# A change to a kernel

A Trainium2 kernel in Tile. Each change is traced through the code before it is run; then its result is given, and at the end why.

## The inputs

From the reference program:

~~~python
kernel_name = 'mk_recurrent_d1_jaxref_r4_34a3f0'
~~~

The reference program's inputs, by name, type and shape:

~~~text
L0_attn_x: float32 [4, 2048, 256]
L0_attn_Wq: float32 [256, 256]
L0_attn_bq: float32 [256]
L0_attn_Wk: float32 [256, 256]
L0_attn_bk: float32 [256]
L0_attn_Wv: float32 [256, 256]
L0_attn_bv: float32 [256]
L0_attn_gamma: float32 [1]
L0_ffn_w_gate: float32 [704, 256]
L0_ffn_w_up: float32 [704, 256]
L0_ffn_w_down: float32 [256, 704]
~~~

## The kernel

This version passes the check below. Lines that stand in the diff are not repeated here, as marked.

~~~python
from contextlib import ExitStack
import concourse.bass as bass
import concourse.tile as tile
from concourse import mybir
from concourse.masks import make_identity
from concourse._compat import with_exitstack
F32 = mybir.dt.float32
BF16 = mybir.dt.bfloat16
F16 = mybir.dt.float16
AF = mybir.ActivationFunctionType
ALU = mybir.AluOpType
AX = mybir.AxisListType
LN_EPS = 1e-5
ATT_EPS = 1e-6
MIN_SCALE = 1e-12
BLK = 16
F16_EXPONENT = 0x7C00
DOWN = 1.0 - 2.0**-24
@with_exitstack
def kernel_body(
    ctx: ExitStack,
    tc: tile.TileContext,
    x: bass.AP,
    wq: bass.AP,
    bq: bass.AP,
    wk: bass.AP,
    bk: bass.AP,
    wv: bass.AP,
    bv: bass.AP,
    gamma: bass.AP,
    w_gate: bass.AP,
    w_up: bass.AP,
    w_down: bass.AP,
    out: bass.AP,
):
    nc = tc.nc
    B, C, L = x.shape
    FF = w_gate.shape[0]
    P = 128
# ... lines 40 to 86 stand in the diff
    nc.gpsimd.memset(ones, 1.0)
    ones16 = const.tile([P, P], BF16, tag="ones16", name="ones16")
    nc.gpsimd.memset(ones16, 1.0)
    rows16 = []
    for i in range(2):
# ... lines 92 to 360 stand in the diff
            for k in range(KC):
# ... lines 362 to 367 stand in the diff
            nc.vector.scalar_tensor_tensor(
                G1[:, c, :], r_b, bqk_col[:, i : i + 1], ps[:, c, :], ALU.mult, ALU.add
            )
# ... lines 371 to 388 stand in the diff
            row = slice(32 * i, 32 * i + 1)
            m16 = alg.tile([P, L], BF16, tag="m16", name=f"m16_{b}_{i}", bufs=2)
            nc.vector.tensor_copy(m16, m_b)
# ... lines 392 to 454 stand in the diff
    'L0_attn_bq',
    'L0_attn_Wk',
    'L0_attn_bk',
    'L0_attn_Wv',
    'L0_attn_bv',
    'L0_attn_gamma',
    'L0_ffn_w_gate',
    'L0_ffn_w_up',
    'L0_ffn_w_down',
]
_OUTS = [((4, 2048, 256), 'float32')]
def kernel(**inputs):
    import numpy as _np
    import concourse.bacc as _bacc
    import concourse.tile as _tile
    from concourse import mybir as _mybir
    from concourse.bass_utils import run_bass_kernel_spmd as _run
    nc = _bacc.Bacc("TRN2", target_bir_lowering=False, num_devices=1)
    arrays, args = {}, []
    for name in _INS:
        a = _np.ascontiguousarray(inputs[name])
        arrays[f"in_{name}_dram"] = a
        args.append(nc.dram_tensor(f"in_{name}_dram", a.shape, _mybir.dt.from_np(a.dtype), kind="ExternalInput").ap())
    for i, (shape, dtype) in enumerate(_OUTS):
        dt = _mybir.dt.from_np(_np.dtype(dtype))
        args.append(nc.dram_tensor(f"out_{i}_dram", shape, dt, kind="ExternalOutput").ap())
    with _tile.TileContext(nc) as tc:
        kernel_body(tc, *args)
    r = _run(nc, [arrays], core_ids=[0])
    got = tuple(r.results[0][f"out_{i}_dram"] for i in range(len(_OUTS)))
    return got[0]
~~~

## The check

Each version is built for the chip and then run in the instruction-level simulator with its race detector on. The run must end, and the outputs must be finite and agree with the reference within bounds. A version can fail by a data race, a semaphore race, a deadlock, NaN or inf, wrong values, a read of memory that it has not written, or a refusal by the build. The simulator fills memory that was never written with NaN and refuses most reads of bytes that still belong to an earlier tile. Tile gives a tile its slot at its first write; tiles of one tag take their slots in the order in which the code first writes them, while other ready work may be reordered; a deadlock over slots is found when the kernel is built.

## Change 1, to the kernel above

~~~diff
--- before.py
+++ after.py
@@ -40,47 +40,65 @@
     T = 2
     GT = T * P
     NG = C // GT
+    N = B * NG
     KC = L // P
     NB = FF // 64
     NIC = (FF + P - 1) // P
+    HF = T * FF
     first_row = [min(ic * P, FF - P) for ic in range(NIC)]
+    I32 = mybir.dt.int32
+    U16 = mybir.dt.uint16
+    ctx.enter_context(tc.manual_schedule())
     const = ctx.enter_context(tc.tile_pool(name="const", bufs=1))
-    wide = ctx.enter_context(tc.tile_pool(name="wide", bufs=2))
     small = ctx.enter_context(tc.tile_pool(name="small", bufs=3))
-    roll = ctx.enter_context(tc.tile_pool(name="roll", bufs=NG + 3))
-    xin = ctx.enter_context(tc.tile_pool(name="xin", bufs=2 * NG))
+    tok = ctx.enter_context(tc.tile_pool(name="tok", bufs=1))
+    alg = ctx.enter_context(tc.tile_pool(name="alg", bufs=1))
     ps_tp = ctx.enter_context(tc.tile_pool(name="ps_tp", bufs=2, space=bass.MemoryType.PSUM))
     ps_gu = ctx.enter_context(tc.tile_pool(name="ps_gu", bufs=2, space=bass.MemoryType.PSUM))
     ps_od = ctx.enter_context(tc.tile_pool(name="ps_od", bufs=3, space=bass.MemoryType.PSUM))
     ps_gr = ctx.enter_context(tc.tile_pool(name="ps_gr", bufs=1, space=bass.MemoryType.PSUM))
-    setup_ctx = ExitStack()
-    setup = setup_ctx.enter_context(tc.tile_pool(name="setup", bufs=1))
-    def group_of(t: bass.AP, b: int, g: int) -> bass.AP:
+    def group_of(t: bass.AP, n: int) -> bass.AP:
+        b, g = divmod(n, NG)
         return t[b, g * GT : (g + 1) * GT, :].rearrange("(p t) d -> p t d", t=T)
     x_sb = {}
-    def load_x(b: int):
-        for g in range(NG):
-            xt = xin.tile([P, T, L], F32, tag="x", name=f"x_{b}_{g}")
-            nc.sync.dma_start(xt, group_of(x, b, g))
-            x_sb[b, g] = xt
+    def load_x(n: int):
+        if n < N:
+            xt = tok.tile([P, T, L], F32, tag="x", name=f"x_{n}", bufs=15)
+            nc.sync.dma_start(xt, group_of(x, n))
+            x_sb[n] = xt
+    chunks = [(j0, min(4, NB - j0)) for j0 in range(0, NB, 4)]
+    wgu_n = []
     load_x(0)
-    wgu_n = setup.tile([P, NB, L], F32, tag="wgu_n", name="wgu_n")
-    nc.scalar.dma_start(wgu_n[0:64], w_gate.rearrange("(j p) k -> p j k", p=64))
-    nc.scalar.dma_start(wgu_n[64:128], w_up.rearrange("(j p) k -> p j k", p=64))
-    wd_n = setup.tile([P, KC, FF], F32, tag="wd_n", name="wd_n")
-    nc.scalar.dma_start(wd_n, w_down.rearrange("(t p) i -> p t i", p=P))
+    for j0, nb in chunks:
+        w = tok.tile([P, HF], F32, tag="h", name=f"wgu_n{j0}", bufs=4)
+        rows = slice(j0 * 64, (j0 + nb) * 64)
+        for p0, part, queue in ((0, w_gate, nc.scalar), (64, w_up, nc.sync)):
+            queue.dma_start(
+                w[p0 : p0 + 64, 0 : nb * L].rearrange("p (j k) -> p j k", k=L),
+                part[rows, :].rearrange("(j p) k -> p j k", p=64),
+            )
+        wgu_n.append(w)
+    load_x(1)
+    load_x(2)
+    wd_n = tok.tile([P, HF], F32, tag="h", name="wd_n", bufs=4)
+    nc.sync.dma_start(
+        wd_n.rearrange("p (t i) -> p t i", t=KC), w_down.rearrange("(t p) i -> p t i", p=P)
+    )
+    load_x(3)
     wqk_n = const.tile([P, 2, KC, L], F32, tag="wqk_n", name="wqk_n")
-    nc.scalar.dma_start(wqk_n[:, 0], wq.rearrange("(t p) k -> p t k", p=P))
-    nc.scalar.dma_start(wqk_n[:, 1], wk.rearrange("(t p) k -> p t k", p=P))
+    nc.sync.dma_start(wqk_n[:, 0], wq.rearrange("(t p) k -> p t k", p=P))
+    nc.sync.dma_start(wqk_n[:, 1], wk.rearrange("(t p) k -> p t k", p=P))
+    load_x(4)
     wv_sb = const.tile([P, KC, L], F32, tag="wv", name="wv_sb")
-    nc.scalar.dma_start(wv_sb, wv.rearrange("(t p) k -> p t k", p=P))
+    nc.sync.dma_start(wv_sb, wv.rearrange("(t p) k -> p t k", p=P))
     bqk_col = const.tile([P, 2 * KC], F32, tag="bqk", name="bqk_col")
-    nc.scalar.dma_start(bqk_col[:, 0:KC], bq.rearrange("(c p) -> p c", p=P))
-    nc.scalar.dma_start(bqk_col[:, KC:], bk.rearrange("(c p) -> p c", p=P))
+    nc.sync.dma_start(bqk_col[:, 0:KC], bq.rearrange("(c p) -> p c", p=P))
+    nc.sync.dma_start(bqk_col[:, KC:], bk.rearrange("(c p) -> p c", p=P))
     bv_col = const.tile([P, KC], F32, tag="bv", name="bv_col")
-    nc.scalar.dma_start(bv_col, bv.rearrange("(c p) -> p c", p=P))
+    nc.sync.dma_start(bv_col, bv.rearrange("(c p) -> p c", p=P))
     gam = const.tile([P, 1], F32, tag="gam", name="gam")
-    nc.scalar.dma_start(gam, gamma.partition_broadcast(P))
+    nc.sync.dma_start(gam, gamma.partition_broadcast(P))
+    load_x(5)
     ident = const.tile([P, P], F32, tag="ident", name="ident")
     make_identity(nc, ident)
     ones = const.tile([P, P], F32, tag="ones", name="ones")
@@ -92,269 +110,301 @@
         r16 = const.tile([P, L], BF16, tag=f"rows{i}", name=f"rows{i}")
         nc.gpsimd.memset(r16, 0.0)
         rows16.append(r16)
-    def per_block(t: bass.AP, n: int) -> bass.AP:
-        return t.unsqueeze(2).to_broadcast([P, n, BLK])
-    def blocks(t: bass.AP) -> bass.AP:
-        return t.rearrange("p (n k) -> p n k", k=BLK)
-    def quantize(src: bass.AP, F: int, nm: str) -> bass.AP:
-        n = F // BLK
+    xns = []
+    for i in range(5):
+        xn = const.tile([P, T, L + 1], F32, tag=f"xn{i}", name=f"xn{i}")
+        nc.gpsimd.memset(xn[:, :, L : L + 1], 1.0)
+        xns.append(xn)
+    nc.scalar.activation(small.tile([P, 1], F32, tag="warm", name="warm"), ones[:, 0:1], AF.Silu)
+    def scaled(src: bass.AP, F: int, kind: str, nm: str):
+        n, a = F // BLK, src.shape[1]
+        most = {"x": T * L, "h": HF}[kind]
         groups = src.rearrange("p a (n k) -> p a n k", k=BLK)
-        sc = small.tile([P, n], F32, tag="sc", name=f"sc_{nm}")
+        sc = small.tile([P, most // BLK], F32, tag=f"sc{kind}", name=f"sc_{nm}")[:, 0:n]
         nc.vector.tensor_reduce(sc, groups, AX.X, ALU.max, apply_absolute_value=True)
         nc.vector.tensor_scalar(sc, sc, 1.0 / 6.0, MIN_SCALE, ALU.mult, ALU.max)
-        inv = small.tile([P, n], F32, tag="half", name=f"inv_{nm}")
+        inv = small.tile([P, most // BLK], F32, tag=f"inv{kind}", name=f"inv_{nm}", bufs=1)[:, 0:n]
         nc.vector.reciprocal(inv, sc)
         nc.vector.tensor_scalar(inv, inv, DOWN, None, ALU.mult)
-        y = wide.tile([P, F], F32, tag="ab", name=f"y_{nm}")
-        a = src.shape[1]
+        y = tok.tile([P, most], F32, tag=f"y{kind}", name=f"y_{nm}", bufs=3 if kind == "h" else 2)[:, 0:F]
         nc.vector.tensor_tensor(
             y.rearrange("p (a n k) -> p a n k", a=a, k=BLK),
             groups,
             inv.rearrange("p (a n) -> p a n", a=a).unsqueeze(3).to_broadcast([P, a, n // a, BLK]),
             ALU.mult,
         )
-        t = wide.tile([P, F], F16, tag="sg", name=f"t_{nm}")
+        t = tok.tile([P, most], F16, tag=f"t{kind}", name=f"t_{nm}", bufs=2)[:, 0:F]
         upper = y.bitcast(BF16).rearrange("p (f two) -> p f two", two=2)[:, :, 1]
         nc.scalar.activation(t, upper, AF.Copy, scale=1.0 + 2.0**-9)
-        m = wide.tile([P, F], BF16, tag="f", name=f"m_{nm}")
-        U16 = mybir.dt.uint16
+        return sc, y, t, F, kind, nm
+    def rounded(state) -> bass.AP:
+        sc, y, t, F, kind, nm = state
+        n = F // BLK
+        most = {"x": T * L, "h": HF}[kind]
+        m = tok.tile([P, most], BF16, tag=f"m{kind}", name=f"m_{nm}")[:, 0:F]
         nc.vector.tensor_scalar(m.bitcast(U16), t.bitcast(U16), F16_EXPONENT, None, ALU.bitwise_and)
         nc.vector.tensor_scalar(m, m.bitcast(F16), 1.0, 96.0, ALU.max, ALU.mult)
-        q = wide.tile([P, F], BF16, tag="acc", name=f"q_{nm}")
+        q = t.bitcast(BF16)
         nc.vector.tensor_tensor(q, m, t, ALU.add)
         nc.vector.tensor_tensor(q, q, m, ALU.subtract)
-        nc.vector.tensor_tensor(blocks(y), blocks(q), per_block(sc, n), ALU.mult)
+        nc.vector.tensor_tensor(
+            y.rearrange("p (n k) -> p n k", k=BLK),
+            q.rearrange("p (n k) -> p n k", k=BLK),
+            sc.unsqueeze(2).to_broadcast([P, n, BLK]),
+            ALU.mult,
+        )
         return y
-    def inv_sqrt(dst: bass.AP, v: bass.AP, nm: str):
+    def inv_sqrt(dst: bass.AP, v: bass.AP, eng, nm: str):
         shape = list(v.shape)
-        y = small.tile(shape, F32, tag=f"isq_y{shape[0]}", name=f"isq_y_{nm}", bufs=1)
-        r = small.tile(shape, F32, tag=f"isq_r{shape[0]}", name=f"isq_r_{nm}", bufs=1)
-        nc.scalar.activation(y, v, AF.Sqrt)
-        nc.vector.reciprocal(r, y)
-        nc.vector.tensor_tensor(r, r, v, ALU.mult)
-        nc.vector.tensor_tensor(y, y, r, ALU.add)
-        nc.vector.tensor_scalar(y, y, 0.5, None, ALU.mult)
-        nc.vector.reciprocal(dst, y)
-    stats = {}
-    def statistics(b: int):
-        mv = small.tile([P, NG * T, 2], F32, tag="mv", name=f"mv_{b}", bufs=2)
-        for g in range(NG):
-            for t in range(T):
-                st = small.tile([P, 6], F32, tag="bn", name=f"bn_{b}_{g}_{t}")
-                nc.vector.bn_stats(st, x_sb[b, g][:, t, :])
-                nc.vector.bn_aggr(mv[:, g * T + t, :], st)
-        ve = small.tile([P, NG * T], F32, tag="ve", name=f"ve_{b}", bufs=2)
+        y = small.tile(shape, F32, tag=f"isq_y{shape}", name=f"isq_y_{nm}")
+        r = small.tile(shape, F32, tag=f"isq_r{shape}", name=f"isq_r_{nm}")
+        nc.vector.tensor_scalar(y.bitcast(I32), v.bitcast(I32), 1, None, ALU.logical_shift_right)
+        nc.vector.tensor_scalar(
+            y.bitcast(I32), y.bitcast(I32), -1.0, float(0x5F3759DF), ALU.mult, ALU.add
+        )
+        for i in range(4):
+            eng.tensor_tensor(r, y, y, ALU.mult)
+            eng.tensor_tensor(r, r, v, ALU.mult)
+            eng.tensor_scalar(r, r, -0.5, 1.5, ALU.mult, ALU.add)
+            eng.tensor_tensor(y if i < 3 else dst, y, r, ALU.mult)
+    stats, xnt, xqt, hs, hq, gates = {}, {}, {}, {}, {}, {}
+    grams, whole = {}, {}
+    def statistics(n: int):
+        if n >= N:
+            return
+        mv = small.tile([P, T, 2], F32, tag="mv", name=f"mv_{n}")
+        st = small.tile([P, T, 6], F32, tag="bn", name=f"bn_{n}")
+        for t in range(T):
+            nc.vector.bn_stats(st[:, t, :], x_sb[n][:, t, :])
+        for t in range(T):
+            nc.vector.bn_aggr(mv[:, t, :], st[:, t, :])
+        ve = small.tile([P, T], F32, tag="ve", name=f"ve_{n}")
         nc.vector.tensor_scalar(ve, mv[:, :, 1], LN_EPS, None, ALU.add)
-        rstd = small.tile([P, NG * T], F32, tag="rstd", name=f"rstd_{b}", bufs=2)
-        inv_sqrt(rstd, ve, f"ln{b}")
-        stats[b] = mv, rstd
-    statistics(0)
-    wgu = const.tile([P, KC, NB * P], F32, tag="wgu", name="wgu")
-    for j0 in range(0, NB, 4):
-        nb = min(4, NB - j0)
-        wz = quantize(wgu_n[:, j0 : j0 + nb, :], nb * L, f"gu{j0}")
-        for c in range(KC):
-            tp = ps_tp.tile([P, 512], F32, tag="tp", name=f"tp_gu{j0}_{c}")
-            for j in range(nb):
-                nc.tensor.transpose(
-                    tp[:, j * P : (j + 1) * P], wz[:, j * L + c * P : j * L + (c + 1) * P], ident
-                )
-            nc.scalar.copy(wgu[:, c, j0 * P : (j0 + nb) * P], tp[:, : nb * P])
-    wdt = const.tile([P, NIC, L], F32, tag="wdt", name="wdt")
-    wdz = quantize(wd_n, KC * FF, "d")
-    for ic in range(NIC):
-        f0 = first_row[ic]
-        tp = ps_tp.tile([P, 512], F32, tag="tp", name=f"tp_d{ic}")
-        for t in range(KC):
-            nc.tensor.transpose(
-                tp[:, t * P : (t + 1) * P], wdz[:, t * FF + f0 : t * FF + f0 + P], ident
-            )
-        seen = ic * P - f0
-        if seen:
-            nc.vector.memset(wdt[0:seen, ic, :], 0.0)
-        nc.scalar.copy(wdt[seen:, ic, :], tp[seen:, :L])
-    wqkt = const.tile([P, KC, 2 * L], F32, tag="wqkt", name="wqkt")
-    for c in range(KC):
-        tp = ps_tp.tile([P, 512], F32, tag="tp", name=f"tp_qk{c}")
-        for s in range(2):
-            for t in range(KC):
-                o = s * L + t * P
-                nc.tensor.transpose(tp[:, o : o + P], wqk_n[:, s, t, c * P : (c + 1) * P], ident)
-        nc.scalar.copy(wqkt[:, c, :], tp)
-    nb_col = const.tile([P, 2 * KC], F32, tag="nb", name="nb_col")
-    nc.vector.tensor_scalar(nb_col, bqk_col, float(C), None, ALU.mult)
-    bv_b = const.tile([P, KC, P], F32, tag="bvb", name="bv_b")
-    for c in range(KC):
-        nc.scalar.activation(bv_b[:, c, :], ones, AF.Copy, scale=bv_col[:, c : c + 1])
-    setup_ctx.close()
-    alg = ctx.enter_context(tc.tile_pool(name="alg", bufs=1))
-    xns = []
-    for i in range(3):
-        xn = const.tile([P, T, L + 1], F32, tag=f"xn{i}", name=f"xn{i}")
-        nc.gpsimd.memset(xn[:, :, L : L + 1], 1.0)
-        xns.append(xn)
-    xnt, gates = {}, {}
-    def front(b: int, g: int, gram):
-        nm = f"{b}_{g}"
-        mv, rstd = stats[b]
-        xn = xns[(b * NG + g) % len(xns)]
+        rstd = small.tile([P, T], F32, tag="rstd", name=f"rstd_{n}")
+        inv_sqrt(rstd, ve, nc.gpsimd, f"ln{n}")
+        stats[n] = mv, rstd
+    def normalize(n: int):
+        if n >= N:
+            return
+        mv, rstd = stats.pop(n)
         for t in range(T):
-            i = g * T + t
             nc.vector.tensor_scalar(
-                xn[:, t, 0:L],
-                x_sb[b, g][:, t, :],
-                mv[:, i, 0:1],
-                rstd[:, i : i + 1],
+                xns[n % len(xns)][:, t, 0:L],
+                x_sb[n][:, t, :],
+                mv[:, t, 0:1],
+                rstd[:, t : t + 1],
                 ALU.subtract,
                 ALU.mult,
             )
+    def evict(dst: bass.AP, src: bass.AP):
+        nc.scalar.copy(dst, src)
+    def gram_step(n: int):
+        if n >= N:
+            return
+        b, g = divmod(n, NG)
+        if g == 0:
+            grams[b] = ps_gr.tile([P, 512], F32, tag="gram", name=f"gram_{b}")
+        xn = xns[n % len(xns)]
         for t in range(T):
             for c, o in ((0, 0), (1, L + 1)):
                 nc.tensor.matmul(
-                    gram[:, o : o + L + 1 - c * P],
+                    grams[b][:, o : o + L + 1 - c * P],
                     xn[:, t, c * P : (c + 1) * P],
                     xn[:, t, c * P : L + 1],
                     start=(g == 0 and t == 0 and c == 0),
                     stop=(g == NG - 1 and t == T - 1),
                     skip_group_check=True,
                 )
-        tp = ps_tp.tile([P, 512], F32, tag="tp", name=f"tp_xn{nm}")
+    def turn_xn(n: int):
+        if n >= N:
+            return
+        xn = xns[n % len(xns)]
+        tp = ps_tp.tile([P, 512], F32, tag="tp", name=f"tp_xn{n}")
         for c in range(KC):
             for t in range(T):
                 o = c * GT + t * P
                 nc.tensor.transpose(tp[:, o : o + P], xn[:, t, c * P : (c + 1) * P], ident)
-        xt = roll.tile([P, KC, GT], F32, tag="xnt", name=f"xnt_{nm}")
-        nc.scalar.copy(xt.rearrange("p c t -> p (c t)"), tp)
-        xnt[b, g] = xt
-        xq = quantize(xn[:, :, 0:L], T * L, f"x{nm}")
-        tp = ps_tp.tile([P, 512], F32, tag="tp", name=f"tp_xq{nm}")
+        xt = tok.tile([P, KC, GT], F32, tag="xnt", name=f"xnt_{n}", bufs=12)
+        evict(xt.rearrange("p c t -> p (c t)"), tp)
+        xnt[n] = xt
+    def scale_x(n: int):
+        return scaled(xns[n % len(xns)][:, :, 0:L], T * L, "x", f"x{n}") if n < N else None
+    x_on_grid = {}
+    def round_x(n: int, state):
+        if n < N:
+            x_on_grid[n] = rounded(state)
+    def turn_xq(n: int):
+        if n >= N:
+            return
+        xq = x_on_grid.pop(n)
+        tp = ps_tp.tile([P, 512], F32, tag="tp", name=f"tp_xq{n}")
         for c in range(KC):
             for t in range(T):
                 o = c * GT + t * P
                 s = t * L + c * P
                 nc.tensor.transpose(tp[:, o : o + P], xq[:, s : s + P], ident)
-        xqt = wide.tile([P, KC, GT], F32, tag="xqt", name=f"xqt_{nm}")
-        nc.scalar.copy(xqt.rearrange("p c t -> p (c t)"), tp)
-        h = wide.tile([P, T * FF], F32, tag="h", name=f"h_{nm}")
-        for t in range(T):
-            for j0 in range(0, NB, 4):
-                nb = min(4, NB - j0)
-                gu = ps_gu.tile([P, 512], F32, tag="gu", name=f"gu_{nm}_{t}_{j0}")
-                for c in range(KC):
-                    nc.tensor.matmul(
-                        gu[:, : nb * P],
-                        xqt[:, c, t * P : (t + 1) * P],
-                        wgu[:, c, j0 * P : (j0 + nb) * P],
-                        start=(c == 0),
-                        stop=(c == KC - 1),
-                    )
-                pair = gu[:, : nb * P].rearrange("p (j s f) -> p j s f", s=2, f=64)
-                si = wide.tile([P, 4, 64], F32, tag="si", name=f"si_{nm}_{t}_{j0}", bufs=3)
-                nc.scalar.activation(si[:, :nb, :], pair[:, :, 0, :], AF.Silu)
-                up = wide.tile([P, 4, 64], F32, tag="up", name=f"up_{nm}_{t}_{j0}", bufs=3)
-                nc.scalar.copy(up[:, :nb, :], pair[:, :, 1, :])
-                o = t * FF + j0 * 64
-                nc.gpsimd.tensor_tensor(
-                    h[:, o : o + nb * 64],
-                    si[:, :nb, :].rearrange("p j f -> p (j f)"),
-                    up[:, :nb, :].rearrange("p j f -> p (j f)"),
-                    ALU.mult,
-                )
-        return h
-    def back(b: int, g: int, h):
-        nm = f"{b}_{g}"
-        hq = quantize(h.rearrange("p (t f) -> p t f", t=T), T * FF, f"h{nm}")
-        hqt = wide.tile([P, NIC, GT], F32, tag="hqt", name=f"hqt_{nm}")
-        for i0 in range(0, NIC, 2):
-            tp = ps_tp.tile([P, 512], F32, tag="tp", name=f"tp_h{nm}_{i0}")
-            for i in range(2):
-                for t in range(T):
-                    o = i * GT + t * P
-                    s = t * FF + first_row[i0 + i]
-                    nc.tensor.transpose(tp[:, o : o + P], hq[:, s : s + P], ident)
-            nc.scalar.copy(hqt[:, i0 : i0 + 2, :].rearrange("p c t -> p (c t)"), tp)
-        od = ps_od.tile([P, T, L], F32, tag="od", name=f"dn_{nm}")
+        xt = tok.tile([P, KC, GT], F32, tag="xqt", name=f"xqt_{n}", bufs=2)
+        evict(xt.rearrange("p c t -> p (c t)"), tp)
+        xqt[n] = xt
+    def gate_up(n: int, t: int, j0: int, nb: int):
+        if n not in hs:
+            hs[n] = tok.tile([P, HF], F32, tag="h", name=f"h_{n}", bufs=4)
+        gu = ps_gu.tile([P, 512], F32, tag="gu", name=f"gu_{n}_{t}_{j0}")
+        for c in range(KC):
+            nc.tensor.matmul(
+                gu[:, : nb * P],
+                xqt[n][:, c, t * P : (t + 1) * P],
+                wgu[:, c, j0 * P : (j0 + nb) * P],
+                start=(c == 0),
+                stop=(c == KC - 1),
+            )
+        pair = gu[:, : nb * P].rearrange("p (j s f) -> p j s f", s=2, f=64)
+        si = tok.tile([P, 4, 64], F32, tag="si", name=f"si_{n}_{t}_{j0}", bufs=3)
+        nc.scalar.activation(si[:, :nb, :], pair[:, :, 0, :], AF.Silu)
+        up = tok.tile([P, 4, 64], F32, tag="up", name=f"up_{n}_{t}_{j0}", bufs=3)
+        nc.scalar.copy(up[:, :nb, :], pair[:, :, 1, :])
+        o = t * FF + j0 * 64
+        nc.gpsimd.tensor_tensor(
+            hs[n][:, o : o + nb * 64],
+            si[:, :nb, :].rearrange("p j f -> p (j f)"),
+            up[:, :nb, :].rearrange("p j f -> p (j f)"),
+            ALU.mult,
+        )
+    def scale_h(n: int):
+        return scaled(hs.pop(n).rearrange("p (t f) -> p t f", t=T), HF, "h", f"h{n}")
+    hqt = {}
+    def turn_h(n: int, i0: int):
+        if i0 == 0:
+            hqt[n] = tok.tile([P, NIC, GT], F32, tag="hqt", name=f"hqt_{n}", bufs=2)
+        tp = ps_tp.tile([P, 512], F32, tag="tp", name=f"tp_h{n}_{i0}")
+        for i in range(2):
+            for t in range(T):
+                o = i * GT + t * P
+                s = t * FF + first_row[i0 + i]
+                nc.tensor.transpose(tp[:, o : o + P], hq[n][:, s : s + P], ident)
+        evict(hqt[n][:, i0 : i0 + 2, :].rearrange("p c t -> p (c t)"), tp)
+    def down(n: int):
+        od = ps_od.tile([P, T, L], F32, tag="od", name=f"dn_{n}")
         for t in range(T):
             for ic in range(NIC):
                 nc.tensor.matmul(
                     od[:, t, :],
-                    hqt[:, ic, t * P : (t + 1) * P],
+                    hqt[n][:, ic, t * P : (t + 1) * P],
                     wdt[:, ic, :],
                     start=(ic == 0),
                     stop=(ic == NIC - 1),
                 )
-        gate = roll.tile([P, T, L], F32, tag="gate", name=f"gate_{nm}")
+        return od
+    def gate_of(n: int, od):
+        gate = tok.tile([P, T, L], F32, tag="gate", name=f"gate_{n}", bufs=8)
         nc.scalar.activation(gate, od, AF.Silu)
-        gates[b, g] = gate
-    def spread(t: bass.AP, nm: str) -> bass.AP:
-        wide_t = alg.tile([P, KC, P], F32, tag="spread", name=f"sp_{nm}", bufs=2)
-        ps = ps_od.tile([P, 512], F32, tag="od", name=f"pb_{nm}")
-        for c in range(KC):
-            nc.scalar.activation(wide_t[:, c, :], ones, AF.Copy, scale=t[:, c : c + 1])
-            nc.tensor.matmul(
-                ps[:, c * P : (c + 1) * P], wide_t[:, c, :], ident, start=True, stop=True
-            )
-        return ps[:, 0:L]
-    def attention(b: int, gram):
+        gates[n] = gate
+    def attend(n: int):
+        M, m_rows = whole[n // NG]
+        od = ps_od.tile([P, T, L], F32, tag="od", name=f"at_{n}")
+        xt = xnt.pop(n)
+        for t in range(T):
+            for c in range(KC):
+                nc.tensor.matmul(
+                    od[:, t, :],
+                    xt[:, c, t * P : (t + 1) * P],
+                    M[:, c, :],
+                    start=(c == 0),
+                    stop=False,
+                )
+            nc.tensor.matmul(od[:, t, :], ones16, m_rows, start=False, stop=True)
+        return od
+    def finish(n: int, od, adder):
+        gate = gates.pop(n)
+        nc.vector.tensor_tensor(gate, gate, od, ALU.mult)
+        adder.tensor_tensor(gate, gate, x_sb.pop(n), ALU.add)
+        nc.sync.dma_start(group_of(out, n), gate)
+    def spread_out(t: bass.AP, nm: str):
+        w = alg.tile([P, KC, P], F32, tag="spread", name=f"sp_{nm}")
+        for c in range(KC):
+            nc.scalar.activation(w[:, c, :], ones, AF.Copy, scale=t[:, c : c + 1])
+        return w
+    def spread_rows(dst: bass.AP, w: bass.AP, nm: str):
+        ps = ps_tp.tile([P, 512], F32, tag="tp", name=f"pb_{nm}")
+        for c in range(KC):
+            nc.tensor.matmul(ps[:, c * P : (c + 1) * P], w[:, c, :], ident, start=True, stop=True)
+        evict(dst, ps[:, 0:L])
+    def attention(b: int):
+        gram = grams[b]
         S = alg.tile([P, KC, L + 1], F32, tag="S", name=f"S_{b}")
-        nc.scalar.copy(S[:, 0, :], gram[:, 0 : L + 1])
-        nc.scalar.copy(S[:, 1, P : L + 1], gram[:, L + 1 : L + 2 + P])
-        ps = ps_od.tile([P, 512], F32, tag="od", name=f"pS_{b}")
+        evict(S[:, 0, :], gram[:, 0 : L + 1])
+        evict(S[:, 1, P : L + 1], gram[:, L + 1 : L + 2 + P])
+        w = spread_out(S[:, :, L], f"u{b}")
+        yield
+        ps = ps_tp.tile([P, 512], F32, tag="tp", name=f"pS_{b}")
         nc.tensor.transpose(ps[:, 0:P], S[:, 0, P:L], ident)
-        nc.scalar.copy(S[:, 1, 0:P], ps[:, 0:P])
-        ps = spread(S[:, :, L], f"u{b}")
-        u_b = alg.tile([P, L], F32, tag="ub", name=f"ub_{b}")
-        nc.scalar.copy(u_b, ps)
-        n2 = small.tile([P, 2 * KC], F32, tag="n2", name=f"n2_{b}")
-        ru = small.tile([P, 2 * KC], F32, tag="ru", name=f"ru_{b}")
+        evict(S[:, 1, 0:P], ps[:, 0:P])
+        u_b = alg.tile([P, L], F32, tag="row", name=f"ub_{b}", bufs=3)
+        spread_rows(u_b, w, f"u{b}")
+        yield
+        n2 = small.tile([P, 2 * KC], F32, tag="n2", name=f"n2_{b}", bufs=1)
+        ru = small.tile([P, 2 * KC], F32, tag="ru", name=f"ru_{b}", bufs=1)
         Q = alg.tile([P, KC, L], F32, tag="Q", name=f"Q_{b}")
-        for i in range(2 * KC):
-            s, t = divmod(i, KC)
-            ps = ps_od.tile([P, 512], F32, tag="od", name=f"px_{b}_{i}")
-            for k in range(KC):
-                nc.tensor.matmul(
-                    ps[:, 0 : L + 1],
-                    wqkt[:, k, i * P : (i + 1) * P],
-                    S[:, k, :],
-                    start=(k == 0),
-                    stop=(k == KC - 1),
-                )
-            prod = alg.tile([P, L], F32, tag="prod", name=f"prod_{b}_{i}", bufs=2)
-            nc.vector.scalar_tensor_tensor(
-                prod,
-                ps[:, 0:L],
-                1.0,
-                wqk_n[:, s, t, :],
-                ALU.mult,
-                ALU.mult,
-                accum_out=n2[:, i : i + 1],
-            )
-            nc.vector.tensor_copy(ru[:, i : i + 1], ps[:, L : L + 1])
+        for s in range(2):
+            xs = []
+            for t in range(KC):
+                i = s * KC + t
+                ps = ps_od.tile([P, 512], F32, tag="od", name=f"px_{b}_{i}")
+                for k in range(KC):
+                    nc.tensor.matmul(
+                        ps[:, 0 : L + 1],
+                        wqkt[:, k, i * P : (i + 1) * P],
+                        S[:, k, :],
+                        start=(k == 0),
+                        stop=(k == KC - 1),
+                    )
+                xs.append(ps)
+            yield
+            for t in range(KC):
+                i = s * KC + t
+                ps = xs[t]
+                prod = alg.tile([P, L], F32, tag="prod", name=f"prod_{b}_{i}")
+                nc.vector.scalar_tensor_tensor(
+                    prod,
+                    ps[:, 0:L],
+                    1.0,
+                    wqk_n[:, s, t, :],
+                    ALU.mult,
+                    ALU.mult,
+                    accum_out=n2[:, i : i + 1],
+                )
+                nc.vector.tensor_copy(ru[:, i : i + 1], ps[:, L : L + 1])
+                if s == 0:
+                    nc.vector.scalar_tensor_tensor(
+                        Q[:, t, :], u_b, bqk_col[:, i : i + 1], ps[:, 0:L], ALU.mult, ALU.add
+                    )
             if s == 0:
-                nc.vector.scalar_tensor_tensor(
-                    Q[:, t, :], u_b, bqk_col[:, i : i + 1], ps[:, 0:L], ALU.mult, ALU.add
-                )
-        r = small.tile([P, 2 * KC], F32, tag="r", name=f"r_{b}")
+                yield
+        r = small.tile([P, 2 * KC], F32, tag="r", name=f"r_{b}", bufs=1)
         nc.vector.tensor_tensor(r, ru, nb_col, ALU.add)
         nc.vector.tensor_tensor(ru, ru, r, ALU.add)
         nc.vector.tensor_tensor(ru, ru, bqk_col, ALU.mult)
         nc.vector.tensor_tensor(n2, n2, ru, ALU.add)
-        inv = small.tile([P, 2 * KC], F32, tag="invn", name=f"inv_{b}")
-        inv_sqrt(inv, n2, f"n{b}")
-        nc.vector.tensor_tensor(r, r, inv, ALU.mult)
+        inv = small.tile([P, 2 * KC], F32, tag="invn", name=f"inv_{b}", bufs=1)
+        inv_sqrt(inv, n2, nc.gpsimd, f"n{b}")
+        nc.gpsimd.tensor_tensor(r, r, inv, ALU.mult)
+        yield
+        yield
         for t in range(KC):
             nc.vector.tensor_scalar(Q[:, t, :], Q[:, t, :], inv[:, t : t + 1], None, ALU.mult)
-        ps = ps_od.tile([P, KC, L], F32, tag="od", name=f"pq_{b}")
+        w = spread_out(r[:, 0:KC], f"r{b}")
+        yield
+        ps = ps_tp.tile([P, KC, L], F32, tag="tp", name=f"pq_{b}")
         for k in range(KC):
             for t in range(KC):
                 nc.tensor.transpose(
                     ps[:, k, t * P : (t + 1) * P], Q[:, t, k * P : (k + 1) * P], ident
                 )
         R = alg.tile([P, KC, L], F32, tag="R", name=f"R_{b}")
-        nc.scalar.copy(R, ps)
-        ps = spread(r[:, 0:KC], f"r{b}")
-        r_b = alg.tile([P, L], F32, tag="rb", name=f"rb_{b}")
-        nc.scalar.copy(r_b, ps)
+        evict(R, ps)
+        r_b = alg.tile([P, L], F32, tag="row", name=f"rb_{b}", bufs=3)
+        spread_rows(r_b, w, f"r{b}")
+        yield
         ps = ps_od.tile([P, KC, L], F32, tag="od", name=f"pa_{b}")
         for c in range(KC):
             j = slice(L + c * P, L + (c + 1) * P)
@@ -362,6 +412,7 @@
                 nc.tensor.matmul(
                     ps[:, c, :], wqkt[:, k, j], R[:, k, :], start=(k == 0), stop=(k == KC - 1)
                 )
+        yield
         G1 = alg.tile([P, KC, L], F32, tag="G1", name=f"G1_{b}")
         for c in range(KC):
             i = KC + c
@@ -371,18 +422,37 @@
             nc.vector.tensor_scalar(
                 G1[:, c, :], G1[:, c, :], inv[:, i : i + 1], 1.0, ALU.mult, ALU.add
             )
+        yield
         ps = ps_od.tile([P, 2, L], F32, tag="od", name=f"pg_{b}")
-        for k in range(KC):
-            nc.tensor.matmul(ps[:, 0, :], ones, G1[:, k, :], start=(k == 0), stop=(k == KC - 1))
-        for k in range(KC):
-            nc.tensor.matmul(
-                ps[:, 1, :], bv_b[:, k, :], G1[:, k, :], start=(k == 0), stop=(k == KC - 1)
-            )
-        tg = alg.tile([P, L], F32, tag="tg", name=f"tg_{b}")
+        for i in range(2):
+            for k in range(KC):
+                nc.tensor.matmul(
+                    ps[:, i, :],
+                    bv_b[:, k, :] if i else ones,
+                    G1[:, k, :],
+                    start=(k == 0),
+                    stop=(k == KC - 1),
+                )
+        pm = ps_od.tile([P, KC, L], F32, tag="od", name=f"pm_{b}")
+        for c in range(KC):
+            for k in range(KC):
+                nc.tensor.matmul(
+                    pm[:, c, :],
+                    wv_sb[:, k, c * P : (c + 1) * P],
+                    G1[:, k, :],
+                    start=(k == 0),
+                    stop=(k == KC - 1),
+                )
+        tg = alg.tile([P, L], F32, tag="row", name=f"tg_{b}", bufs=3)
         nc.vector.scalar_tensor_tensor(tg, r_b, ATT_EPS, ps[:, 0, :], ALU.mult, ALU.add)
         nc.vector.reciprocal(tg, tg)
         nc.vector.tensor_scalar(tg, tg, gam, None, ALU.mult)
-        m_b = alg.tile([P, L], F32, tag="mb", name=f"mb_{b}")
+        M = alg.tile([P, KC, L], F32, tag="M", name=f"M_{b}", bufs=2)
+        nc.vector.tensor_tensor(M, pm, tg.unsqueeze(1).to_broadcast([P, KC, L]), ALU.mult)
+        for c in range(KC):
+            d = M[:, c, c * P : (c + 1) * P]
+            nc.gpsimd.tensor_tensor(d, d, ident, ALU.add)
+        m_b = alg.tile([P, L], F32, tag="row", name=f"mb_{b}", bufs=3)
         nc.vector.tensor_tensor(m_b, tg, ps[:, 1, :], ALU.mult)
         r16 = rows16[b % 2]
         for i in range(3):
@@ -392,63 +462,149 @@
             nc.gpsimd.tensor_copy(r16[row, :], m16[row, :])
             if i < 2:
                 nc.vector.tensor_tensor(m_b, m_b, m16, ALU.subtract)
-        ps = ps_od.tile([P, KC, L], F32, tag="od", name=f"pm_{b}")
-        for c in range(KC):
-            for k in range(KC):
-                nc.tensor.matmul(
-                    ps[:, c, :],
-                    wv_sb[:, k, c * P : (c + 1) * P],
-                    G1[:, k, :],
-                    start=(k == 0),
-                    stop=(k == KC - 1),
-                )
-        M = alg.tile([P, KC, L], F32, tag="M", name=f"M_{b}", bufs=2)
-        nc.vector.tensor_tensor(
-            M, ps, tg.unsqueeze(1).to_broadcast([P, KC, L]), ALU.mult
-        )
-        for c in range(KC):
-            d = M[:, c, c * P : (c + 1) * P]
-            nc.vector.tensor_tensor(d, d, ident, ALU.add)
-        return M, r16
-    def finish(b: int, g: int, M, m_rows):
-        od = ps_od.tile([P, T, L], F32, tag="od", name=f"at_{b}_{g}")
-        xt, gate = xnt.pop((b, g)), gates.pop((b, g))
-        for t in range(T):
-            for c in range(KC):
-                nc.tensor.matmul(
-                    od[:, t, :],
-                    xt[:, c, t * P : (t + 1) * P],
-                    M[:, c, :],
-                    start=(c == 0),
-                    stop=False,
-                )
-            nc.tensor.matmul(od[:, t, :], ones16, m_rows, start=False, stop=True)
-        nc.vector.tensor_tensor(gate, gate, od, ALU.mult)
-        nc.gpsimd.tensor_tensor(gate, gate, x_sb.pop((b, g)), ALU.add)
-        nc.sync.dma_start(group_of(out, b, g), gate)
-    order = [(b, g) for b in range(B) for g in range(NG)]
-    grams, whole = {}, {}
-    def start(b: int, g: int):
-        if g == 0:
-            grams[b] = ps_gr.tile([P, 512], F32, tag="gram", name=f"gram_{b}")
-        h = front(b, g, grams[b])
-        if g == NG - 1:
-            whole[b] = attention(b, grams[b])
-        return h
-    h = start(0, 0)
-    for i, (b, g) in enumerate(order):
-        ahead = start(*order[i + 1]) if i + 1 < len(order) else None
-        back(b, g, h)
-        h = ahead
-        if b > 0 and 1 <= g <= NG // 2:
-            finish(b - 1, 2 * g - 2, *whole[b - 1])
-            finish(b - 1, 2 * g - 1, *whole[b - 1])
-        if b + 1 < B and g == NG // 2:
-            load_x(b + 1)
-        if b + 1 < B and g == NG // 2 + 1:
-            statistics(b + 1)
-    for g in range(NG):
-        finish(B - 1, g, *whole[B - 1])
+        whole[b] = M, r16
+    wgu = const.tile([P, KC, NB * P], F32, tag="wgu", name="wgu")
+    def scale_gu(i: int):
+        nb = chunks[i][1]
+        return scaled(wgu_n[i][:, 0 : nb * L].unsqueeze(1), nb * L, "h", f"gu{i}")
+    def turn_gu(i: int, wz):
+        j0, nb = chunks[i]
+        for c in range(KC):
+            tp = ps_tp.tile([P, 512], F32, tag="tp", name=f"tp_gu{j0}_{c}")
+            for j in range(nb):
+                nc.tensor.transpose(
+                    tp[:, j * P : (j + 1) * P], wz[:, j * L + c * P : j * L + (c + 1) * P], ident
+                )
+            evict(wgu[:, c, j0 * P : (j0 + nb) * P], tp[:, : nb * P])
+    wdt = const.tile([P, NIC, L], F32, tag="wdt", name="wdt")
+    def turn_d(wdz):
+        for ic in range(NIC):
+            f0 = first_row[ic]
+            tp = ps_tp.tile([P, 512], F32, tag="tp", name=f"tp_d{ic}")
+            for t in range(KC):
+                nc.tensor.transpose(
+                    tp[:, t * P : (t + 1) * P], wdz[:, t * FF + f0 : t * FF + f0 + P], ident
+                )
+            seen = ic * P - f0
+            if seen:
+                nc.gpsimd.memset(wdt[0:seen, ic, :], 0.0)
+            evict(wdt[seen:, ic, :], tp[seen:, :L])
+    wqkt = const.tile([P, KC, 2 * L], F32, tag="wqkt", name="wqkt")
+    def turn_qk():
+        for c in range(KC):
+            tp = ps_tp.tile([P, 512], F32, tag="tp", name=f"tp_qk{c}")
+            for s in range(2):
+                for t in range(KC):
+                    o = s * L + t * P
+                    nc.tensor.transpose(
+                        tp[:, o : o + P], wqk_n[:, s, t, c * P : (c + 1) * P], ident
+                    )
+            evict(wqkt[:, c, :], tp)
+    nb_col = const.tile([P, 2 * KC], F32, tag="nb", name="nb_col")
+    bv_b = const.tile([P, KC, P], F32, tag="bvb", name="bv_b")
+    def spread_biases():
+        nc.gpsimd.tensor_scalar(nb_col, bqk_col, float(C), None, ALU.mult)
+        for c in range(KC):
+            nc.scalar.activation(bv_b[:, c, :], ones, AF.Copy, scale=bv_col[:, c : c + 1])
+    statistics(0)
+    w0 = scale_gu(0)
+    normalize(0)
+    gram_step(0)
+    turn_xn(0)
+    s0 = scale_x(0)
+    turn_gu(0, rounded(w0))
+    round_x(0, s0)
+    turn_xq(0)
+    for t in range(T):
+        gate_up(0, t, *chunks[0])
+    w1 = scale_gu(1)
+    statistics(1)
+    turn_gu(1, rounded(w1))
+    for t in range(T):
+        gate_up(0, t, *chunks[1])
+    normalize(1)
+    w2 = scale_gu(2)
+    gram_step(1)
+    turn_xn(1)
+    s1 = scale_x(1)
+    turn_gu(2, rounded(w2))
+    for t in range(T):
+        gate_up(0, t, *chunks[2])
+    round_x(1, s1)
+    turn_xq(1)
+    statistics(2)
+    normalize(2)
+    gram_step(2)
+    turn_xn(2)
+    s2 = scale_x(2)
+    statistics(3)
+    round_x(2, s2)
+    normalize(3)
+    statistics(4)
+    turn_qk()
+    for t in range(T):
+        for chunk in chunks:
+            gate_up(1, t, *chunk)
+    turn_xq(2)
+    wd = scaled(wd_n.unsqueeze(1), HF, "h", "d")
+    h_state = scale_h(0)
+    wdz = rounded(wd)
+    hq[0] = rounded(h_state)
+    gram_step(3)
+    turn_xn(3)
+    s3 = scale_x(3)
+    h_state = scale_h(1)
+    round_x(3, s3)
+    hq[1] = rounded(h_state)
+    normalize(4)
+    statistics(5)
+    spread_biases()
+    load_x(6)
+    load_x(7)
+    load_x(8)
+    att = None
+    for s in range(2, N + 2):
+        load_x(s + 7)
+        if s < N:
+            for t in range(T):
+                for chunk in chunks:
+                    gate_up(s, t, *chunk)
+        if s == 2:
+            turn_d(wdz)
+        n = s - 2
+        turn_h(n, 0)
+        turn_h(n, 2)
+        gram_step(s + 2)
+        turn_h(n, 4)
+        hq.pop(n)
+        turn_xn(s + 2)
+        if s + 2 < N and (s + 2) % NG == NG - 1:
+            att = attention((s + 2) // NG)
+        if att:
+            next(att, None)
+        if s < N:
+            h_state = scale_h(s)
+        od = down(n)
+        if att:
+            next(att, None)
+        s_x = scale_x(s + 2)
+        gate_of(n, od)
+        turn_xq(s + 1)
+        f = s - 8
+        od = attend(f) if f >= 0 else None
+        if att:
+            next(att, None)
+        if s < N:
+            hq[s] = rounded(h_state)
+        if od is not None:
+            finish(f, od, nc.gpsimd)
+        if att:
+            next(att, None)
+        round_x(s + 2, s_x)
+        normalize(s + 3)
+        statistics(s + 4)
+    for f in range(N - 6, N):
+        finish(f, attend(f), nc.vector)
 _INS = [
     'L0_attn_x',
     'L0_attn_Wq',
~~~

### Trace

1. Hunks in order. Setup: adds N, HF, I32, U16 and `tc.manual_schedule()`. It replaces pools `wide`, `roll`, `xin`, `setup` by `tok`, opens `alg` earlier, loads x by group index n (tag "x", 15 slots), and moves the w_gate, w_up and w_down loads to tag "h" (4) with most DMAs on sync. Middle: xn grows from 3 to 5, `quantize` splits into `scaled` and `rounded`, and `inv_sqrt` becomes a bit seed plus Newton. `front`/`back`/`finish` become small stages, and `attention` becomes a generator. Tail: weight turning becomes functions, followed by a hand-written prologue and a loop over s. PSUM pools keep 2+2+3+1 = 8 banks.

2. Sizes. Output (4, 2048, 256) gives B=4, C=2048, L=256, GT=256, NG=8, N=32, KC=2. The calls `turn_h(n, 0/2/4)` need NIC=6; three prologue chunks need NB from 9 to 12, so FF is 704 or 768. The inputs give `L0_ffn_w_gate` as [704, 256], so FF is 704. The `seen` code suits 704: NB=11, HF=1408, first_row[5]=576, seen=64.

3. Space, in bytes per partition for FF=704.
 - const: wgu 11264, wdt 6144, wqkt 4096, wqk_n 4096, wv 2048, ident and ones 1024, ones16 256, rows 1024, xn 5×2056=10280, bvb 1024, columns 44; 41300.
 - tok: x 30720, h 22528, yx 4096, yh 16896, tx 2048, th 5632, mx 1024, mh 2816, xnt 24576, xqt 4096, si+up 6144, hqt 12288, gate 16384; 149248.
 - alg: spread 1024, S 2056, row 3072, Q 2048, prod 1024, R 2048, G1 2048, M 4096, m16 1024; 18440.
 - small: about 2380.
 The sum is 211368. Rounding each tile up to 32 bytes adds about 856, giving 212224. The Trainium skill's SBUF page puts usable space at about 208 KiB, 212992. It fits narrowly at 704; at 768 it would not.

4. Does tag "x" run out? Before the loop x_0..x_8 are loaded; `load_x(s + 7)` gives x_9 at s=2 and x_14 at s=7. At s=8 x_15 is the sixteenth tile and needs x_0, whose last reader is `finish(0)`, written later in the same iteration. So the load stands on the sync queue until the gpsimd add of finish(0). Does that add need anything that sync issues later? It needs gate_0 (s=2), attend(0) (xnt_0, M of batch 0) and x_0, already loaded. PE, ACT and DVE work before it in iteration 8 uses x up to x_12 (`statistics(12)`), loaded earlier. Gate slots: gate_6 is written at s=8, and gate_8 at s=10 is the first to need out(0), which sync issues after x_15. No cycle exists on per-engine queues. The last such load is x_31 at s=24, waiting on finish(16) at s=24, the same shape. Whether manual scheduling keeps order per engine or globally is not visible in the printed lines; this remains a risk.

5. Tag "h": wgu_n0, 1, 2, wd_n, then h_0. h_0 replaces wgu_n0, last read in `scale_gu(0)`; h_1 follows `scale_gu(1)`; h_2 follows `scale_gu(2)`; h_3 at s=3 follows `scaled(wd_n…)`; h_s needs h_{s-4}, scaled at s-4 or earlier in the prologue. All releases come earlier in the text.

6. Tag "yh", three slots: gu0, gu1, gu2, d, h0, h1, h2. y_d follows turn_gu(0); y_h0 follows turn_gu(1); y_h1 follows turn_gu(2). y_h2 needs y_d: `turn_d(wdz)` runs at s=2 before `scale_h(2)`. At s the tile h_{s-3} was turned at s-1. For "th" with two slots: d, h0, then `rounded(wd)` frees one before scale_h(1). "yx": x_{s+2} needs x_s, read by turn_xq(s) at s-1. Each closes.

7. xnt, 12 slots: `turn_xn(s + 2)` needs xnt_{s-10}, attended at s-2. xqt, 2: xqt_{s+1} replaces xqt_{s-1}, used in the previous iteration. xn has five buffers: normalize(s+3) overwrites xn(s-2), whose readers are past. normalize(5) at s=2 finds statistics(5) from the prologue.

8. Is `whole[b]` set before use? The generator has yields: 1 after S, 1 after u_b, 2 for s=0, 1 for s=1, 2 after inv_sqrt, then after Q, r_b, pa, G1: eleven, so the twelfth `next` ends it. Four calls per iteration from s=8b+5 finish it at the last call of s=8b+7. attend(8b) comes at s=8b+8. For b=3 it spans s=29 to 31; the loop runs to 33 with f=25, and the tail takes 26 to 31. Every name exists in time.

9. PSUM od, three banks. At s=8b+5: dn, at, px0, px1; dn is released by `gate_of` before px1, at by `finish`, px0/px1 by the fourth call. At 8b+6: px2, px3, dn are three; call six reads px2 and px3 before attend. At 8b+7: dn, pa, at; call eleven reads pa, finish reads at, then pg and pm are written and read within call twelve. Gram: batch b is evicted in call one at 8b+5, and the next gram starts at s=8b+6. Its single `start` clears the bank's bits, so the second column range overwrites first, as the PSUM page states. No bank is held past its successor.

10. alg "row": ub, rb, tg, mb. mb takes ub's slot, last read in call four by Q. "spread" is reused after spread_rows of u. M with two slots: batch b+2 writes at 8b+23, attend of batch b ends at 8b+15.

11. Values. The seed does a logical shift on int32 alone, then y·(-1)+0x5F3759DF in fp32. The Vector page says integers are exact only below 2^24, so the seed loses some low bits, harmless before four Newton steps that square a small error. `q = t.bitcast(BF16)` writes the same two bytes it reads, element for element. Weight chunks with `unsqueeze(1)` keep 16-wide blocks because 256 and 704 divide by 16. `wdz` indices t·FF+f0 match the load's (t i) layout.

12. Engine legality: gpsimd receives rstd work, M diagonals, the wdt memset, nb_col and final adds, all SBUF. DVE instructions take at most one PSUM tensor. `warm` reads `ones` after its memset. nb_col and bv_b are written by `spread_biases()` before any attention; wqkt by turn_qk; wdt rows 0..63 of block 5 by memset, the rest by evict.

13. Weighing: no certain fault was found. The riskiest access is x_15's load into x_0's slot; it closes by `adder.tensor_tensor(gate, gate, x_sb.pop(n), ALU.add)`, which depends on nothing later on sync. Tight space comes second. A build-time slot deadlock would be the likeliest failure; the forecast is a pass.

Verdict before the run: it passes the check (chance of passing: 76 in 100).

### Result

The version passed the check. It also gave the right result on a Trainium2 chip.

## Why change 1 passed

A near version deadlocked:

~~~text
DeadlockException: Deadlock detected!
Tile x_15_1881 (needed by I-1882, InstDMACopy from kernel.py::67) is waiting for a slot of tag 'x' of pool 'tok' (bufs=15); all of that tag's slots are held by x_0_81, x_10_912, x_11_1080, x_12_1248, x_13_1447, x_14_1660, x_1_92, x_2_94, x_3_98, x_4_103, x_5_114, x_6_713, x_7_715, x_8_717, x_9_719.
Tile gu_2_0_8_738 (needed by I-739, InstMatmult from kernel.py::254) is waiting for a slot of tag 'gu' of pool 'ps_gu' (bufs=2); all of that tag's slots are held by gu_2_0_0_722, gu_2_0_4_730.
[cut]
~~~

From that version to this one:

~~~diff
--- before.py
+++ after.py
@@ -127,5 +127,5 @@
         nc.vector.reciprocal(inv, sc)
         nc.vector.tensor_scalar(inv, inv, DOWN, None, ALU.mult)
-        y = tok.tile([P, most], F32, tag=f"y{kind}", name=f"y_{nm}", bufs=2)[:, 0:F]
+        y = tok.tile([P, most], F32, tag=f"y{kind}", name=f"y_{nm}", bufs=3 if kind == "h" else 2)[:, 0:F]
         nc.vector.tensor_tensor(
             y.rearrange("p (a n k) -> p a n k", a=a, k=BLK),
@@ -145,5 +145,5 @@
         nc.vector.tensor_scalar(m.bitcast(U16), t.bitcast(U16), F16_EXPONENT, None, ALU.bitwise_and)
         nc.vector.tensor_scalar(m, m.bitcast(F16), 1.0, 96.0, ALU.max, ALU.mult)
-        q = tok.tile([P, most], BF16, tag=f"q{kind}", name=f"q_{nm}")[:, 0:F]
+        q = t.bitcast(BF16)
         nc.vector.tensor_tensor(q, m, t, ALU.add)
         nc.vector.tensor_tensor(q, q, m, ALU.subtract)
~~~

The tightest place is the "yh" ring. Its tiles are first written in the order gu0, gu1, gu2, d, h0, h1, h2, and `bufs=3 if kind == "h" else 2` gives it three slots. So y_d takes gu0's slot, y_h0 gu1's and y_h1 gu2's, all read by earlier `turn_gu` calls. y_h2 takes y_d's slot, and `turn_d(wdz)` comes before `scale_h(2)`.

With `bufs=2`, y_h1 needs y_d's slot. y_d is last read by `turn_d(wdz)`, which PE reaches only after every `gate_up(2, …)`. Likely, under `tc.manual_schedule()`, each engine keeps the written order. ACT then stands at h1's `nc.scalar.activation(t, upper, …)`, ahead of the Silu and copy that free group 2's "gu" banks. PE stops at the third chunk, as the message says: gu_2_0_8_738 waits while gu_2_0_0_722 and gu_2_0_4_730 hold both slots. The waiting x_15_1881 is downstream: x_0 is released by `finish(0)`, never reached.

The third slot costs 5632 bytes at FF=704. `q = t.bitcast(BF16)` drops the "qx" and "qh" tiles, 3840 bytes, and keeps the total under the page's limit. The slot-order rule comes from the stated check; the cycle from code and message.

The trace in hindsight. The forecast was right. Step 6 decided it: it walked "yh" with three slots and closed y_h2 on `turn_d(wdz)`, the release the near version lacked for y_h1. It did not notice that the third slot is what saves y_h1.

Step 4 is false in "uses x up to x_12 (`statistics(12)`)": that call follows `finish(0)` in iteration 8, so work before it reaches x_11. Step 13 is false in "The riskiest access is x_15's load": that wait clears here, and in the near version it is only a consequence.

Step 12 is too broad in "final adds": the last six are given to `nc.vector`. Step 3 rests on FF=704, which the inputs give; its sum recounts to 211368. The pass settles its space doubt and step 4's doubt about slot deadlock under manual scheduling.

To carry over. When a stage is hand-scheduled, list each tag's first writes in order and check that no reused slot's last reader waits for the new write, including through the engine queues that reader sits behind. When a held tile's last reader waits, through the engine queues, for a later first write of its tag, as with the weight turned late here, one slot more can break the cycle.
